# A change to a kernel

A Trainium2 kernel in raw Bass. Each change is traced through the code before it is run; then its result is given, and at the end why.

## The inputs

From the reference program:

~~~python
kernel_name = 'mk_adaln_ffn_d2_seqx_r8_12a081'
~~~

The reference program's inputs, by name, type and shape:

~~~text
x: float32 [8, 128, 512]
itok_B_2_6: int32 [8]
itok_B_0_23: int32 [8]
L0_cond_W_gate: float32 [1376, 512]
L0_cond_W_up: float32 [1376, 512]
L0_cond_W_down: float32 [512, 1376]
L0_cond_A_gate: float32 [1, 16, 16, 512]
L0_cond_B_gate: float32 [1, 16, 1376, 16]
L0_cond_A_up: float32 [1, 16, 16, 512]
L0_cond_B_up: float32 [1, 16, 1376, 16]
L0_cond_A_down: float32 [1, 16, 16, 1376]
L0_cond_B_down: float32 [1, 16, 512, 16]
L0_ffn_gate_w: float32 [1792, 512]
L0_ffn_gate_su: float32 [1792, 4]
L0_ffn_gate_sv: float32 [4, 512]
L0_ffn_up_w: float32 [1792, 512]
L0_ffn_up_su: float32 [1792, 4]
L0_ffn_up_sv: float32 [4, 512]
L0_ffn_down_w: float32 [512, 1792]
L0_ffn_down_su: float32 [512, 4]
L0_ffn_down_sv: float32 [4, 1792]
L1_cond_W: float32 [512, 512]
L1_cond_b: float32 [512]
L1_cond_lora_As: float32 [32, 512, 16]
L1_cond_lora_Bs: float32 [32, 16, 512]
L1_ffn_gate_q: int32 [1792, 512]
L1_ffn_gate_s: float32 [1792, 4]
L1_ffn_up_q: int32 [1792, 512]
L1_ffn_up_s: float32 [1792, 4]
L1_ffn_down_q: int32 [512, 1792]
L1_ffn_down_s: float32 [512, 14]
~~~

## The kernel

This version passes the check below. Parts that the changes do not touch are left out, as marked.

~~~python
from collections import namedtuple
from contextlib import ExitStack
import concourse.bass as bass
from concourse import mybir
F32 = mybir.dt.float32
F32R = mybir.dt.float32r
I32 = mybir.dt.int32
ALU = mybir.AluOpType
ACT = mybir.ActivationFunctionType
P = 128
H = 512
HK = H // P
TOK = 1024
CT = 512
CH = TOK // CT
NB = 8
BC = NB // CH
R = 16
RB = BC * R
# ... lines 20 to 22 left out
NKD = (F0 + P - 1) // P
SR = 4
# ... lines 25 to 33 left out
CUT = 6
BA = CUT * 2 * P
BB = 2 * F0 + H - BA
BP = 2 * P
NBP = NKD + H // BP
PAIRS = NB // 2
PT = TOK // PAIRS
PR = 2 * R
assert 4 * PR == P
WARM = 12
Phase = namedtuple("Phase", "name kind layer part tiles first t0 s0 g0 d0 m0 raw0 loads prep")
def plan_phases():
# ... lines 46 to 57 left out
    phases = []
    for name, kind, layer, part, tiles, first, loads, prep in steps:
# ... lines 60 to 62 left out
        phases.append(Phase(name, kind, layer, part, tiles, first, t0, s0, g0, d0, m0, tuple(raw0), loads, prep))
# ... lines 64 to 73 left out
    return phases
Group = namedtuple("Group", "n name k by m ea ev")
def plan_groups():
    gate_up = [("g", 0, "a"), ("g", 1, "v"), ("u", 0, "a"), ("g", 2, "v"), ("u", 1, "v"), ("u", 2, "a"), ("u", 3, "v"), ("g", 3, "v")]
    groups = []
    def add(n, name, k, by):
        last = groups[-1] if groups else None
        ea, ev = (last.ea, last.ev) if last else (0, 0)
# ... lines 82 to 95 left out
def adaln_ffn(nc, d, out):
    phases = plan_phases()
    following = dict(zip(phases, phases[1:]))
    groups = plan_groups()
    group_of = {(g.n, g.name, g.k): g for g in groups}
    named = {ph.name: ph for ph in phases}
    with ExitStack() as ctx:
        at = {}
        def place(name, shape, dt, offset):
            return nc.alloc_sbuf_tensor_at(name, shape, dt, offset=offset)
# ... lines 106 to 108 left out
        def sem(name):
            return ctx.enter_context(nc.semaphore(name))
        KB = 1024
        at["top"] = (nc.sbuf_base + 63) // 64 * 64
        for name, size in (("h", 32 * KB), ("xp", 16 * KB), ("act_hi", ACT_TILES * 4 * KB), ("act_lo", ACT_TILES * 4 * KB),
                           ("w", 24 * KB), ("gated", 4 * KB), ("lora0", 11 * KB + BB * PAIRS * 4),
                           ("t", 8 * KB), ("t_hi", 4 * KB), ("mask", 2 * KB), ("pack", 4 * (F1 + 3 * H)), ("lora_b1", 8 * KB), ("small", 896)):
            region(name, size)
        h_hi = place("h_hi", [P, HK, TOK], F32R, at["h"])
        h_lo = place("h_lo", [P, HK, TOK], F32R, at["h"] + 16 * KB)
        xp = place("xp", [P, HK, TOK], F32, at["xp"])
        act_hi = place("act_hi", [P, ACT_TILES, TOK], F32R, at["act_hi"])
        act_lo = place("act_lo", [P, ACT_TILES, TOK], F32R, at["act_lo"])
# ... lines 122 to 125 left out
        warm = place("warm", [P, CT], F32R, at["gated"])
        a_dn = place("a_dn", [P, NKD, CH, 2 * RB], F32R, at["lora0"])
        b_rows = place("b_rows", [P, PAIRS, BB], F32R, at["lora0"] + 11 * KB)
        b_raw = place("b_raw", [P, PAIRS, BB], F32, at["lora0"] + 11 * KB)
        y_hi = place("y_hi", [P, HK, TOK], F32R, at["lora0"])
        y_lo = place("y_lo", [P, HK, TOK], F32R, at["lora0"] + 16 * KB)
# ... lines 132 to 138 left out
        x_hi, x_lo = ({n: place(f"x{n}_{part}", [P, HK // 2, CT], F32R, x_at[n] + 4 * KB * at_half) for n in x_at}
                      for at_half, part in enumerate(("hi", "lo")))
        x_total = {n: place(f"x{n}_total", [P, HK // 2, CT], F32, x_at[n] + 4 * KB) for n in (6, 4, 3, 1, 7)}
        w7_hi, w7_lo = ([place(f"w7_{part}{s}", [P, 7 * 2 * P], F32R, place_of) for s, place_of in enumerate(places)]
                        for part, places in (("hi", (at["lora0"], at["w"])), ("lo", (at["lora_b1"], at["w"] + 7 * KB))))
        w_raw_first = place("w_raw_first", [P, WT], F32, x_at[7])
        w7_total = [place(f"w7_total{s}", [P, 7 * 2 * P], F32, place_of) for s, place_of in enumerate((at["lora_b1"], at["w"] + 7 * KB))]
        spare = [[at["gated"], at["gated"] + 2 * KB] + [at["t"] + 2 * KB * n for n in range(4)],
                 [at["t_hi"], at["t_hi"] + 2 * KB, at["lora0"] + 7 * KB, at["lora0"] + 9 * KB, at["lora0"] + 35 * KB, at["w"] + 14 * KB]]
        m2_copy, diff, part_sum, up0, gate0, gate1 = ([place(f"{name}_{s}", [P, CT], F32, spare[s][n]) for s in range(2)]
                                                      for n, name in enumerate(("m2_copy", "diff", "part_sum", "up0", "gate0", "gate1")))
# ... lines 150 to 155 stand in the diff
        last_q = place("last_q", [P, ACT_TILES * P], I32, at["act_hi"] + 24 * KB)
        last_f = place("last_f", [P, ACT_TILES * P], F32, at["act_hi"] + 20 * KB)
        s_wide = place("s_wide", [P, P * ACT_TILES], F32, at["lora0"] + 12 * KB)
        s_row = nc.dram_tensor("s_row", (1, P * ACT_TILES), F32, kind="Internal").ap()
        last_cut = 4 * P
        last_hi, last_lo = ([place(f"last_{part}{n}", [P, size], F32R, where) for n, (size, where) in
                             enumerate(zip((last_cut, ACT_TILES * P - last_cut), places))]
                            for part, places in (("hi", (at["w"] + 10 * KB, at["w"] + 14 * KB)), ("lo", (at["lora0"] + 36 * KB, at["mask"]))))
        down_sum = place("down_sum", [P, 3, TOK], F32, at["t"])
        down_more = [place(f"down_more{n}", [P, TOK], F32, x) for n, x in enumerate((at["lora_b1"], at["lora_b1"] + 4 * KB, at["h"] + 28 * KB))]
# ... lines 166 to 171 left out
        pack_raw = place("pack_raw", [P, PACK], F32, at["xp"] + 4 * NB * NKD * R)
        a_gu_raw = place("a_gu_raw", [P, NB, HK * 2 * R], F32, at["act_hi"] + 20 * KB)
        a_gu_hi = place("a_gu_hi", [P, HK, CH, 2, BC, R], F32R, at["act_lo"] + 16 * KB)
        a_gu_lo = place("a_gu_lo", [P, HK, CH, 2, BC, R], F32R, at["act_lo"] + 20 * KB)
        b_hi = place("b_hi", [P, 2, PAIRS, BP], F32R, at["lora_b1"])
        short_hi = place("short_hi", [P, H], F32R, at["act_lo"] + 24 * KB)
        short_part = place("short_part", [P, H], F32, at["act_lo"] + 26 * KB)
        small = at["small"]
        ids0 = place("ids0", [1, NB], I32, small)
# ... lines 181 to 186 stand in the diff
        s_down = place("s_down", [P, HK * NT1], F32, small + 672)
        assert small + 896 <= nc.sbuf_usable_end
        ps_gates, ps_ups, ps_downs = (ctx.enter_context(nc.psum_tensor(f"ps_{n}", [P, TOK], F32)) for n in ("gate", "up", "down"))
        ps_m = ctx.enter_context(nc.psum_tensor("ps_m", [P, WT], F32))
        ps_gate, ps_up, ps_down = ([ps[:, c * CT:(c + 1) * CT] for c in range(CH)] for ps in (ps_gates, ps_ups, ps_downs))
        group_banks = [ps_gates, ps_m, ps_downs, ps_ups]
        seven_banks = [(ps_up[0], ps_gate[1], ps_gate[0]), (ps_down[1], ps_down[0], ps_up[1])]
        raw_in, first_raw_in = [sem(f"raw_in{s}") for s in range(2)], sem("first_raw_in")
        warm_zero = sem("warm_zero")
# ... lines 196 to 198 left out
        x_again = sem("x_again")
        ids_in = [sem(f"ids_in{layer}") for layer in range(2)]
        bias_in, s_in = sem("bias_in"), sem("s_in")
        a_gu_in, b_in = ([sem(f"{n}{c}") for c in range(CH)] for n in ("a_gu_in", "b_in"))
        a_dn_in, b_again_in = sem("a_dn_in"), sem("b_again_in")
        a1_in, b1_in = sem("a1_in"), sem("b1_in")
        pack_zero, pack_in = sem("pack_zero"), sem("pack_in")
        mask_step, mask_ready = sem("mask_step"), sem("mask_ready")
        rows_ready = sem("rows_ready")
# ... lines 208 to 214 stand in the diff
        m_ready = sem("m_ready")
        w_prod = sem("w_prod")
        w_hi_done, w_ready = sem("w_hi_done"), sem("w_ready")
        gate_ready, up_ready = sem("gate_ready"), sem("up_ready")
        silu_done, prod_done = sem("silu_done"), sem("prod_done")
        act_hi_done, act_ready = sem("act_hi_done"), sem("act_ready")
        down_ready = sem("down_ready")
        x_summed, x_hi_done, x_ready = sem("x_summed"), sem("x_hi_done"), sem("x_ready")
        w_summed, piece_hi_done, piece_ready = sem("w_summed"), sem("piece_hi_done"), sem("piece_ready")
# ... lines 224 to 242 left out
        t_hi_rows, t_lo_rows_done = sem("t_hi_rows"), sem("t_lo_rows_done")
        out_done = sem("out_done")
        def chunk(c):
            return slice(c * CT, (c + 1) * CT)
# ... lines 247 to 256 left out
        def columns(ph):
            return WT if ph.kind == "gate_up" else k_count(ph) * P
        def slot(ph, jj, i):
            return (ph.s0 + jj) % 2
        def raw_count(ph, i, jj):
            return ph.raw0[slot(ph, jj, i)] + 16 * ph.loads * (i + jj // 2 + 1)
        def b_piece(ph, j):
            return ph.first + j
        def piece_cols(p):
            start = (p if p < CUT else p - CUT) * BP
# ... lines 267 to 272 stand in the diff
            p = {"cond gate/up a": j + 2, "cond down a": CUT + j - 1, "cond gate/up b": CUT + j + 3}[ph.name]
            first, last = (3, CUT) if ph.name == "cond gate/up a" else (CUT, NBP)
            return p if first <= p < last else None
        def pair_tokens(pair):
            return slice(pair * PT, (pair + 1) * PT)
        def quarter(n):
            return slice(n * PR, (n + 1) * PR)
        def unit_banks(ph, i, jj, c):
            if ph is phases[0] and isinstance(i, int) and 2 * i + jj == 1:
                return [ps[:, :] for ps in ps_down] if c == 0 else [ps_m[:, chunk(g)] for g in range(2)]
# ... lines 283 to 317 left out
        def tile_steps(eng, ph, step, in_loop=True, peeled=0):
# ... lines 319 to 339 left out
        def is_seven(ph):
            return ph is not None and ph.layer == "ffn0" and ph.kind == "gate_up"
# ... lines 342 to 355 left out
        def x_part(operand, k):
            return operand[:, :, :] if k is None else operand[:, k, :]
        def x_block(half, c, k=None):
            start = half * HK // 2
            return xp[:, start:start + HK // 2, chunk(c)] if k is None else xp[:, start + k, chunk(c)]
# ... lines 361 to 364 left out
        def ready_together(ph, i, jj):
            return ph is phases[0] and 2 * i + jj < 2
        def first_phase_weights(prepare, j, slot_free=lambda count: None):
            first = phases[0]
# ... lines 369 to 377 left out
        def load_b(eng, b, part, done):
            e = eng.value_load(ids0[0:1, b:b + 1], min_val=0, max_val=d["b0"].shape[0] - 1)
            row = 3 * PR + b % 2 * R
            n, start = (BA, 0) if part == 0 else (BB, BA)
            eng.dma_start(b_raw[row:row + R, b // 2, 0:n],
# ... lines 383 to 385 left out
        def _(sp):
# ... lines 387 to 427 left out
            load_tile(phases[0], 0, 1)
# ... lines 429 to 431 left out
            for ph in phases:
# ... lines 433 to 441 left out
                    sp.dma_start(s_wide[:, :], s_row.to_broadcast([P, P * ACT_TILES])).then_inc(s_wide_in, 16)
                if ph.name == "ffn0 down a":
                    col = (HK - 1) * NT1 + ACT_TILES
                    sp.dma_start(s_row.rearrange("a (p k) -> (a p) k", k=ACT_TILES),
                                 d["ffn1_down_s"][:, col:col + ACT_TILES]).then_inc(s_row_in, 16)
                    sp.wait_ge(x_ready, len(x_pieces))
                    sp.dma_start(xp[:, :, :], d["x"].rearrange("k p n -> p k n")).then_inc(x_again, 16)
                unloaded = 0
                if ph is phases[0]:
# ... lines 451 to 456 stand in the diff
                pairs = ph.tiles // 2
                if ph.kind == "gate_up":
                    with sp.Fori(unloaded, pairs) as i:
                        load_tile(ph, i, 0)
                        load_tile(ph, i, 1)
                    if ph.tiles % 2:
                        load_tile(ph, pairs, 0)
                else:
                    for o in range(ph.tiles):
# ... lines 466 to 469 left out
                        if ph.name == "cond down b" and o == 1:
                            sp.wait_ge(b_ready, NBP)
# ... lines 472 to 491 left out
            sp.dma_start(out[HK - 1][:, CT + CT // 2:TOK], xp[:, HK - 1, CT + CT // 2:TOK]).then_inc(out_done, 16)
            sp.wait_ge(out_done, 16 * (CH * HK + 1))
        @block.gpsimd
        def _(pool):
# ... lines 496 to 520 left out
            for q in range(3):
                for v in range(4):
                    row = 32 * q + SR * v
                    pool.dma_start(pack_raw[row:row + SR, :], d["factors"][q]).then_inc(pack_in, 16)
# ... lines 525 to 528 left out
            def seven_sums(ph, j):
                q = tile_of(ph, j)
                raw, low = seven_raw(ph, j), w7_total[j % 2]
# ... lines 532 to 535 left out
                half = raw.rearrange("p (r h n) -> p r h n", r=2, h=2)
                nc.gpsimd.tensor_tensor(low[:, pieces[1]].rearrange("p (r n) -> p r n", r=2), half[:, :, 0],
                                        half[:, 0:1, 1].to_broadcast([P, 2, 2 * P]), ALU.add).then_inc(w_summed, 1)
                nc.gpsimd.tensor_tensor(low[:, 12 * P:14 * P], raw[:, 4 * P:6 * P], raw[:, 6 * P:8 * P], ALU.add).then_inc(w_summed, 1)
                nc.gpsimd.tensor_tensor(low[:, 8 * P:12 * P], raw[:, 0:4 * P], raw[:, 4 * P:8 * P], ALU.subtract).then_inc(w_summed, 1)
# ... lines 541 to 558 left out
            for b in range(NB):
                e = pool.value_load(ids1[0:1, b:b + 1], min_val=0, max_val=d["a1"].shape[0] - 1)
                pool.dma_start(a1_raw[:, b, :], d["a1"][ds(e, 1)].rearrange("a p n -> (a p) n")).then_inc(a1_in, 16)
                row = 3 * PR + b % 2 * R
                pool.dma_start(b1_raw[row:row + R, b // 2, :], d["b1"][ds(e, 1)].rearrange("a r n -> (a r) n")).then_inc(b1_in, 16)
# ... lines 564 to 599 left out
        def _(act):
            def integers(n):
                cols = slice(0, stored_columns(n))
                act.wait_ge(int_in[int_slot(n)], 16 * (n // 2 + 1))
                if n == 0:
                    act.wait_ge(m_ready, sum(p.tiles for p in phases if p.prep == "scale"))
                if n > 2:
                    act.wait_ge(group_ready, last_group(n - 3) + 1)
                nc.scalar.activation(w_q[:, n % 3, cols], w_int[:, int_slot(n), cols], ACT.Copy).then_inc(int_done, 1)
            def tile_hi(ph, i, jj):
# ... lines 610 to 614 left out
                nc.scalar.activation(w_hi[:, s, n], w_raw[:, s, n], ACT.Copy).then_inc(w_hi_done, 1)
            def hi_of_b(p):
                cols = piece_cols(p)
                n = cols.stop - cols.start
                if p == 0:
                    for c in range(CH):
                        act.wait_ge(b_in[c], 16 * BC)
                elif p > 1:
                    act.wait_ge(b_ready, p - 1)
                if p == CUT:
                    act.wait_ge(b_again_in, 16 * NB)
# ... lines 626 to 640 stand in the diff
            def hi_of_b1(pair):
                act.wait_ge(b1_in, 16 * NB)
                raw = b1_raw[quarter(3), pair, :]
                nc.scalar.activation(b1_hi[quarter(3), pair, :], raw, ACT.Copy)
                nc.scalar.activation(b1_rows[quarter(0), pair, :], raw, ACT.Copy)
                nc.scalar.activation(b1_rows[quarter(2), pair, :], raw, ACT.Copy).then_inc(b1_hi_done, 1)
            def hi_of_a1():
                act.wait_ge(a1_in, 16 * NB)
                for c in range(CH):
                    nc.scalar.activation(a1[:, :, c, 0:RB].rearrange("p k (b r) -> p k b r", r=R),
                                         a1_raw[:, c * BC:(c + 1) * BC, :].rearrange("p b (k r) -> p k b r", r=R),
                                         ACT.Copy).then_inc(a1_hi_done, 1)
            def hi_of_a_dn():
                act.wait_ge(a_dn_in, 16 * 2 * NB)
                for c in range(CH):
                    for rows, k0, k1 in ((P, 0, NKD - 1), (F0_TAIL, NKD - 1, NKD)):
                        nc.scalar.activation(a_dn[0:rows, k0:k1, c, 0:RB].rearrange("p k (b r) -> p k b r", r=R),
                                             a_dn_raw[0:rows, c * BC:(c + 1) * BC, k0 * R:k1 * R].rearrange("p b (k r) -> p k b r", r=R),
                                             ACT.Copy).then_inc(a_dn_hi_done, 1)
            def hi_of_pack():
                act.wait_ge(pack_in, 16 * 12)
                nc.scalar.activation(pack_long[:, :], pack_raw[:, 0:F1], ACT.Copy).then_inc(pack_hi_done, 1)
                nc.scalar.activation(short_hi[:, :], pack_raw[:, F1:PACK], ACT.Copy).then_inc(pack_hi_done, 1)
            def gate_up_tile(ph, i, jj):
                m = widths(ph, i, jj)
                for c in range(CH):
# ... lines 667 to 670 left out
                    nc.scalar.activation(gated[0:m, c, :], unit_banks(ph, i, jj, c)[0][0:m, :], ACT.Silu).then_inc(silu_done, 1)
# ... lines 672 to 676 left out
            def gate_up_hi(ph, i, jj, c):
                m = widths(ph, i, jj)
                act.wait_ge(prod_done, ph.g0 + CH * (2 * i + jj) + c + 1)
                nc.scalar.activation(act_hi[0:m, ds(2 * i + jj, 1), chunk(c)].rearrange("p a n -> p (a n)"),
                                     gated[0:m, c, :], ACT.Copy).then_inc(act_hi_done, 1)
            def unit_silu(u):
                part, j = divmod(u, ACT_TILES)
                act.wait_ge(dve_read, group_of[part * (ACT_TILES + HK) + j, "g", 3].ev)
                nc.scalar.activation(gate_sum[:, u % 4, :], gate_sum[:, u % 4, :], ACT.Silu).then_inc(gate_done, 1)
            def unit_hi(u):
                for c in range(CH):
                    act.wait_ge(half_done[c], u + 1)
                nc.scalar.activation(act_hi[:, u % ACT_TILES, :], gate_sum[:, u % 4, :], ACT.Copy).then_inc(unit_hi_done, 1)
            def scaled(g, out_):
                act.wait_ge(group_ready, g.m + 1)
                nc.scalar.activation(out_, group_bank(g), ACT.Copy, scale=group_scale(g)).then_inc(act_read, 1)
# ... lines 693 to 708 left out
            def group_down(n, part, o):
                m, last = HK * part + o, ACT_TILES * (part + 1) - 1
# ... lines 711 to 713 left out
                if o == 1:
                    unit_hi(last)
                scaled(group_of[n, "d", 2], down_more[m % 3][:, :])
                if o == 0:
                    unit_silu(last)
# ... lines 719 to 723 left out
            def last_weights_hi():
                for part in range(2):
                    act.wait_ge(last_scaled, 1)
                    nc.scalar.activation(last_hi[part][:, :], last_f[:, last_part(part)], ACT.Copy).then_inc(last_hi_done, 1)
            def x_high(n, k):
# ... lines 729 to 734 left out
                nc.scalar.activation(x_part(x_hi[n], k), x_value(n, k), ACT.Copy, scale=-1.0 if n == 7 else 1.0).then_inc(x_hi_done, 1)
            def m2_to_sbuf(q):
                act.wait_ge(seven_done, seven_count(q, 2))
                nc.scalar.activation(m2_copy[q % ACT_TILES % 2][:, :], seven_banks[q % ACT_TILES % 2][2][:, :], ACT.Copy).then_inc(m2_copied, 1)
            def piece_hi(ph, j, piece):
# ... lines 740 to 749 left out
                nc.scalar.activation(w7_hi[j % 2][:, pieces[piece]], value, ACT.Copy).then_inc(done, 1)
            def seven_act_hi(ph, j, c):
                act.wait_ge(prod_done, products_done(ph, j) + c + 1)
                value = (up0, gate1)[c][j % 2]
                nc.scalar.activation(act_hi[:, j, chunk(c)], value[:, :], ACT.Copy).then_inc(act_hi_done, 1)
            def seven_tile(ph, j, nxt):
# ... lines 756 to 762 left out
                if nxt is ph:
# ... lines 764 to 767 left out
                nc.scalar.activation(gate0[j % 2][:, :], bank[:, :], ACT.Silu).then_inc(gate0_silu, 1)
                if q == 0:
                    piece_hi(ph, j + 1, 1)
                if nxt is ph:
# ... lines 772 to 775 left out
                nc.scalar.activation(gate1[j % 2][:, :], gate1[j % 2][:, :], ACT.Silu).then_inc(gate1_silu, 1)
                if nxt is not ph:
                    for c in range(CH):
                        seven_act_hi(ph, j, c)
            def down_tile(ph, o, chunks=range(CH)):
                for c in chunks:
                    if ph.name == "ffn0 down b":
                        act.wait_ge(sum_done, ph.d0 + CH * o + c + 1)
                        nc.scalar.activation(h_hi[:, o, chunk(c)], xp[:, o, chunk(c)], ACT.Copy).then_inc(h_hi_done, 1)
                    elif ph.name == "cond1":
                        act.wait_ge(sum_done, ph.d0 + CH * o + c + 1)
                        nc.scalar.activation(y_hi[:, o, chunk(c)], gated[:, c, :], ACT.Copy).then_inc(h_hi_done, 1)
            def small_t(base, scale):
                for c in range(CH):
                    act.wait_ge(t_sums, base + c + 1)
                    nc.scalar.activation(gated[0:RB, c, :], ps_m[RB:2 * RB, chunk(c)], ACT.Copy, scale=scale).then_inc(t_lo_rows, 1)
                    if base == CH and c == 0:
                        for piece in range(2):
# ... lines 794 to 799 stand in the diff
                    act.wait_ge(w_first_in[item[1]], 16)
                    nc.scalar.activation(w_hi[:, 0, half], w_raw[:, 0, half], ACT.Copy).then_inc(start_hi, 1)
                else:
                    _, c, k = item
                    act.wait_ge(x_in[c][k], 16)
                    nc.scalar.activation(h_hi[:, k, chunk(c)], xp[:, k, chunk(c)], ACT.Copy).then_inc(start_hi, 1)
            for c in range(CH):
                act.wait_ge(a_gu_in[c], 16 * BC)
                for g in range(2):
# ... lines 809 to 820 stand in the diff
                    if has_adapters(ph):
                        adapters_step(ph, 2 * i + jj)
                        return
                    if is_seven(ph):
                        seven_tile(ph, 2 * i + jj, nxt)
                        return
                    if nxt is not None and ph.kind == "gate_up" and ph is not phases[0] and (not isinstance(i, int) or 2 * i + jj > 0):
                        act.wait_ge(up_ready, ph.g0 + CH * (2 * i + jj))
                    if ph is phases[0]:
# ... lines 830 to 833 left out
                    elif nxt is not None:
# ... lines 835 to 848 left out
                def adapters_step(ph, o):
# ... lines 850 to 855 left out
                    if ph.name == "cond1" and o == 0:
                        act.wait_ge(last_in, 16)
                        nc.scalar.activation(last_f[:, :], last_q[:, :], ACT.Copy).then_inc(last_f_done, 1)
# ... lines 859 to 875 left out
                def between_tiles(ph, j):
                    p = next_piece(ph, j)
                    if p is not None:
                        hi_of_b(p)
                    if ph is phases[0] and j == 3:
                        hi_of_a_dn()
                    if ph is phases[0] and j == 4:
# ... lines 883 to 911 left out
        def _(dve):
# ... lines 913 to 917 left out
            def lo(out_, value, hi):
                return nc.vector.tensor_tensor(out_, value, hi.bitcast(F32), ALU.subtract)
            def tile_product(ph, i, jj):
                s, n = slot(ph, jj, i), columns(ph)
                dve.wait_ge(raw_in[s], raw_count(ph, i, jj))
                dve.wait_ge(m_ready, ph.m0 + 2 * i + jj + 1)
                nc.vector.tensor_tensor(w_raw[:, s, 0:n], w_raw[:, s, 0:n], ps_m[:, 0:n], ALU.mult).then_inc(w_prod, 1)
            def tile_lo(ph, i, jj):
                s, n = slot(ph, jj, i), slice(0, columns(ph))
                dve.wait_ge(w_hi_done, ph.t0 + 2 * i + jj)
                lo(w_lo[:, s, n], w_raw[:, s, n], w_hi[:, s, n]).then_inc(w_ready, 1)
            def lo_of_b(p):
                cols = piece_cols(p)
# ... lines 931 to 945 stand in the diff
                dve.wait_ge(b1_hi_done, pair + 1)
                raw, hi = b1_raw[quarter(3), pair, :], b1_hi[quarter(3), pair, :]
                lo(b1_rows[quarter(1), pair, :], raw, hi).then_inc(b1_step, 1)
                dve.wait_ge(b1_step, pair + 1)
                lo(b1_rows[quarter(3), pair, :], raw, hi).then_inc(b1_ready, 1)
            def lo_of_a1():
                for c in range(CH):
                    dve.wait_ge(a1_hi_done, c + 1)
                    hi, low = (a1[:, :, c, x * RB:(x + 1) * RB].rearrange("p k (b r) -> p k b r", r=R) for x in range(2))
                    lo(low, a1_raw[:, c * BC:(c + 1) * BC, :].rearrange("p b (k r) -> p k b r", r=R), hi).then_inc(a1_ready, 1)
            def lo_of_a_dn():
                n = 0
                for c in range(CH):
                    for rows, k0, k1 in ((P, 0, NKD - 1), (F0_TAIL, NKD - 1, NKD)):
                        n += 1
                        dve.wait_ge(a_dn_hi_done, n)
                        hi, low = (a_dn[0:rows, k0:k1, c, x * RB:(x + 1) * RB].rearrange("p k (b r) -> p k b r", r=R) for x in range(2))
                        lo(low, a_dn_raw[0:rows, c * BC:(c + 1) * BC, k0 * R:k1 * R].rearrange("p b (k r) -> p k b r", r=R),
                           hi).then_inc(a_dn_ready, 1)
            def pack_rows():
                dve.wait_ge(rows_ready, 1)
                link(nc.vector.tensor_scalar(row_id[:, 1:2], row_id[:, 0:1], 2, 1, ALU.logical_shift_right, ALU.bitwise_and))
                link(nc.vector.tensor_scalar(row_id[:, 2:3], row_id[:, 0:1], 3, 1, ALU.logical_shift_right, ALU.bitwise_and))
                link(nc.vector.tensor_scalar(row_id[:, 3:4], row_id[:, 0:1], 5, None, ALU.logical_shift_right))
                link(nc.vector.tensor_copy(sel[:, 0:1], row_id[:, 1:2]))
                link(nc.vector.tensor_copy(sel[:, 2:3], row_id[:, 2:3]))
                link(nc.vector.tensor_copy(sel[:, 10:11], row_id[:, 3:4]))
                for a in (0, 2):
                    link(nc.vector.tensor_scalar(sel[:, a + 1:a + 2], sel[:, a:a + 1], -2.0, 1.0, ALU.mult, ALU.add))
                for q in range(3):
                    link(nc.vector.tensor_scalar(sel[:, 11:12], sel[:, 10:11], float(q), None, ALU.is_equal))
                    for a in range(2):
                        link(nc.vector.tensor_tensor(sel[:, 4 + 2 * q + a:5 + 2 * q + a], sel[:, 2 + a:3 + a], sel[:, 11:12], ALU.mult))
# ... lines 979 to 1004 left out
            def gate_up_lo(ph, i, jj, c):
                m, j = widths(ph, i, jj), ds(2 * i + jj, 1)
                dve.wait_ge(act_hi_done, ph.g0 + CH * (2 * i + jj) + c + 1)
                lo(act_lo[0:m, j, chunk(c)].rearrange("p a n -> p (a n)"), gated[0:m, c, :],
# ... lines 1009 to 1049 left out
            def last_tile(n, m):
# ... lines 1051 to 1055 left out
                for k, before, to in ((3, 2, here), (4, 1, both), (5, 3, here), (6, 4, both)):
                    dve.wait_ge(dve_read, group_of[n, "l", before].ev)
                    added(group_of[n, "l", k], to).then_inc(dve_read, 1)
# ... lines 1059 to 1069 left out
            def last_weights_lo():
                for part in range(2):
                    dve.wait_ge(last_hi_done, part + 1)
                    lo(last_lo[part][:, :], last_f[:, last_part(part)], last_hi[part][:, :]).then_inc(last_ready, 1)
# ... lines 1074 to 1079 left out
            def x_low(n, k):
                dve.wait_ge(x_hi_done, x_count(n, k))
                low, value, hi = x_part(x_lo[n], k), x_value(n, k), x_part(x_hi[n], k)
                if n == 7:
                    nc.vector.scalar_tensor_tensor(out=low, in0=value, scalar=-1.0, in1=hi.bitcast(F32),
                                                   op0=ALU.mult, op1=ALU.subtract).then_inc(x_ready, 1)
                else:
                    lo(low, value, hi).then_inc(x_ready, 1)
            def piece_lo(ph, j, piece):
# ... lines 1089 to 1094 left out
                lo(w7_lo[j % 2][:, cols], value, w7_hi[j % 2][:, cols]).then_inc(w_ready if piece == 2 else piece_ready, 1)
            def block_sums(ph, j, part):
                raw, low = seven_raw(ph, j), w7_total[j % 2]
                half = raw.rearrange("p (r h n) -> p r h n", r=2, h=2)
# ... lines 1099 to 1101 left out
                elif part == 1:
                    nc.vector.tensor_tensor(low[:, 12 * P:14 * P], raw[:, 4 * P:6 * P], raw[:, 6 * P:8 * P], ALU.add).then_inc(w_summed, 1)
                else:
                    nc.vector.tensor_tensor(low[:, 8 * P:12 * P], raw[:, 0:4 * P], raw[:, 4 * P:8 * P], ALU.subtract).then_inc(w_summed, 1)
            def first_weights(ph):
                dve.wait_ge(first_raw_in, 16)
                dve.wait_ge(m_ready, 1)
                raw = w_raw_first[:, :]
                nc.vector.tensor_tensor(raw, raw, ps_gates[:, :], ALU.mult).then_inc(w_prod, 1)
# ... lines 1111 to 1136 left out
            def seven_tile(ph, j, nxt):
# ... lines 1138 to 1141 left out
                if nxt is not ph:
# ... lines 1143 to 1151 left out
                if nxt is ph:
# ... lines 1153 to 1156 left out
                if nxt is ph:
# ... lines 1158 to 1165 left out
                if nxt is ph:
# ... lines 1167 to 1175 left out
                if nxt is not ph:
                    seven_products(ph, j)
            def down_tile(ph, o, chunks=range(CH)):
# ... lines 1179 to 1190 left out
                for c in range(CH):
                    here = xp[:, o, chunk(c)]
                    hs = h_seen(ph) + CH * o + c + 1
                    if ph.name == "ffn0 down b":
                        dve.wait_ge(h_hi_done, hs)
                        lo(h_lo[:, o, chunk(c)], here, h_hi[:, o, chunk(c)]).then_inc(h_ready, 1)
                    elif ph.name == "cond1":
                        dve.wait_ge(h_hi_done, hs)
                        lo(y_lo[:, o, chunk(c)], gated[:, c, :], y_hi[:, o, chunk(c)]).then_inc(h_ready, 1)
            def small_t(base, scale):
# ... lines 1201 to 1209 left out
                for c in range(CH):
                    lo_of_t(base, c, 1)
            nc.vector.memset(warm[:, :].bitcast(F32), 0.0).then_inc(warm_zero, 1)
            for n, item in enumerate(start):
                dve.wait_ge(start_hi, n + 1)
                if item[0] == "w":
                    half = slice(item[1] * HK * P, (item[1] + 1) * HK * P)
                    lo(w_lo[:, 0, half], w_raw[:, 0, half], w_hi[:, 0, half]).then_inc(start_lo, 1)
                else:
                    _, c, k = item
                    lo(h_lo[:, k, chunk(c)], xp[:, k, chunk(c)], h_hi[:, k, chunk(c)]).then_inc(start_lo, 1)
            for c in range(CH):
                for g in range(2):
                    dve.wait_ge(a_gu_hi_done, 2 * c + g + 1)
# ... lines 1224 to 1241 stand in the diff
                    dve.wait_ge(x_again, 16)
                if ph.name == "cond1":
                    dve.wait_ge(bias_in, 16)
                def step(i, jj, nxt, ni, njj, ph=ph):
                    if has_adapters(ph):
                        adapters_step(ph, 2 * i + jj)
                        return
                    if is_seven(ph):
                        seven_tile(ph, 2 * i + jj, nxt)
                        return
                    if nxt is not None and nxt.prep != "split":
                        tile_product(nxt, ni, njj)
                    if ph is phases[0]:
# ... lines 1255 to 1258 left out
                    elif nxt is not None:
# ... lines 1260 to 1311 left out
                        x_low(3, 1)
                        x_low(1, 1)
                        x_low(5, 1)
                        x_sum(7, 0)
                        x_sum(7, 1)
                        seven_diff(nxt, 0)
                        x_low(7, 0)
                        x_low(7, 1)
                def between_tiles(ph, j):
# ... lines 1321 to 1326 stand in the diff
                        pack_long_factors()
                    if ph is phases[0] and j == 5:
                        pack_short_factors()
                tile_steps(dve, ph, step, in_loop=False)
            dve.wait_ge(s_in, 16 * 4)
            for part in range(2):
                n = part * (ACT_TILES + HK)
                for j in range(ACT_TILES):
                    group_tile(n + j, ACT_TILES * part + j, j > 0)
# ... lines 1336 to 1348 left out
        def _(pe):
            def sums(ps, m, s, col, ks, rhs_hi, rhs_lo, rows=lambda k: P, before=lambda k: None, start=True, stop=False):
                last = None
                for n, k in enumerate(ks):
                    before(k)
                    r = rows(k)
# ... lines 1355 to 1357 left out
                    last = nc.tensor.matmul(ps[0:m, :], w_lo[0:r, s, cols], rhs_hi(k, r), start=False,
                                            stop=stop and n == len(ks) - 1)
                return last
            def adapters(ps, m, b, col, g, c):
                for half in range(2):
                    pair = 2 * c + half
                    last = nc.tensor.matmul(ps[0:m, pair_tokens(half)], b[:, pair, col:col + m], t_rows[:, g, pair_tokens(pair)],
                                            start=False, stop=half == 1)
                return last
            def adapter_t(c, a_cols, ks, rhs_hi, rhs_lo, rows=lambda k: P, start=True, stop=True):
                last = None
                for n, k in enumerate(ks):
                    r = rows(k)
                    nc.tensor.matmul(ps_m[:, chunk(c)], a_cols(k)[0:r, :], rhs_hi(k, r), start=start and n == 0, stop=False)
                    last = nc.tensor.matmul(ps_m[:, chunk(c)], a_cols(k)[0:r, :], rhs_lo(k, r), start=False,
                                            stop=stop and n == len(ks) - 1)
                return last
            def scales(ph, i, jj, ps=ps_m):
# ... lines 1376 to 1380 left out
                last = None
                if ph.kind == "gate_up":
                    for g in range(2):
                        for k in range(HK):
                            q = g * HK + k
                            last = nc.tensor.matmul(ps[:, q * P:(q + 1) * P], pack_short[:, g, k * P:(k + 1) * P],
                                                    pack_long[:, ds((ph.first + 2 * i + jj) * P, P)], start=True, stop=True)
                else:
                    o = 2 * i + jj
                    for k in range(k_count(ph)):
                        last = nc.tensor.matmul(ps[:, k * P:(k + 1) * P], pack_long[:, (ph.first + k) * P:(ph.first + k + 1) * P],
                                                pack_short[:, 2, o * P:(o + 1) * P], start=True, stop=True)
                last.then_inc(m_ready, 1)
            def gate_up_tile(ph, i, jj):
                s, m = slot(ph, jj, i), widths(ph, i, jj)
                pe.wait_ge(w_ready, ph.t0 + 2 * i + jj)
                for c in range(CH):
                    n = ph.g0 + CH * (2 * i + jj) + c
                    for g, (ps, read, ready) in enumerate(((ps_gate, silu_done, gate_ready), (ps_up, prod_done, up_ready))):
                        if not isinstance(i, int) or n >= CH:
                            pe.wait_ge(read, n - 3 if ph is phases[0] and 2 * i + jj == 2 else n - 1)
# ... lines 1402 to 1404 left out
                        last = sums(ps[c], m, s, g * HK * P, range(HK), lambda k, r, c=c: h_hi[0:r, k, chunk(c)],
                                    lambda k, r, c=c: h_lo[0:r, k, chunk(c)], before=input_ready, stop=ph.layer != "cond")
                        if ph.layer == "cond":
                            last = gate_up_adapters(ps[c], m, ph, 2 * i + jj, g, c)
                        last.then_inc(ready, 1)
            def seven_free(q, n):
                before = bank_before(q)
                if n == 2 and before is not None:
                    pe.wait_ge(up0_done, before + 1)
                elif n == 3 and before is not None:
                    pe.wait_ge(prod_done, products_done(named["cond1"], 0) - CH * (2 * ACT_TILES - before - 1))
                elif n == 1 and before is not None:
# ... lines 1417 to 1427 left out
            def seven_tile(ph, j):
# ... lines 1429 to 1434 left out
                for n in seven_order(q):
# ... lines 1436 to 1438 left out
                        pe.wait_ge(w_ready, ph.t0 + j)
                    seven_free(q, n)
                    more = n in (4, 5, 7) or n == 6 and q > 0
                    for k in range(HK // 2):
                        if q == 0:
                            pe.wait_ge(x_ready, x_count(n, k))
                        cols = slice(seven_cols(n) + k * P, seven_cols(n) + (k + 1) * P)
                        nc.tensor.matmul(banks[n][:, :], w7_hi[s][:, cols], x_hi[n][:, k, :], start=not more and k == 0, stop=False, skip_group_check=more)
                        nc.tensor.matmul(banks[n][:, :], w7_hi[s][:, cols], x_lo[n][:, k, :], start=False, stop=False, skip_group_check=more)
# ... lines 1448 to 1456 stand in the diff
                for g, ps in enumerate(unit_banks(ph, 0, j, c)):
                    def input_ready(k, c=c, g=g):
                        if j == 0:
                            pe.wait_ge(start_lo, max(started("w", g), started("x", c, k)))
                    last = sums(ps, P, s, g * HK * P, range(HK), lambda k, r, c=c: h_hi[:, k, chunk(c)],
                                lambda k, r, c=c: h_lo[:, k, chunk(c)], before=input_ready)
                if j == 0:
                    last.then_inc(base_done, 1)
            def first_tiles(ph):
                for c in range(CH):
                    unit_base(ph, 0, c)
                for c in range(CH):
                    pe.wait_ge(a_gu_ready, 2 * (c + 1))
                    for k in range(HK):
                        a_h, a_l = (a[:, k, c].rearrange("p g b r -> p (g b r)") for a in (a_gu_hi, a_gu_lo))
                        for n, (a, x) in enumerate(((a_h, h_hi), (a_h, h_lo), (a_l, h_hi))):
                            last = nc.tensor.matmul(ps_m[:, chunk(c)], a, x[:, k, chunk(c)], start=k == 0 and n == 0,
                                                    stop=k == HK - 1 and n == 2)
                    last.then_inc(t_sums, 1)
# ... lines 1476 to 1485 left out
            def group(g, hi, lo):
                bank, col = group_bank(g), (g.k + HK * (g.name == "u")) * P
                weights = w_q[:, g.n % 3, col:col + P]
                for c in range(CH):
                    nc.tensor.matmul(bank[:, chunk(c)], weights, hi[:, chunk(c)], start=True, stop=False)
                    last = nc.tensor.matmul(bank[:, chunk(c)], weights, lo[:, chunk(c)], start=False, stop=True)
                last.then_inc(group_ready, 1)
# ... lines 1493 to 1496 left out
            def last_rest():
                bank = last_bank(ACT_TILES)
                pe.wait_ge(last_ready, 2)
                for k in range(ACT_TILES):
                    part = int(k * P >= last_cut)
                    cols = slice(k * P - part * last_cut, (k + 1) * P - part * last_cut)
                    hi, low = (act[:, k, chunk(1)] for act in (act_hi, act_lo))
                    nc.tensor.matmul(bank, last_hi[part][:, cols], hi, start=k == 0, stop=False)
                    nc.tensor.matmul(bank, last_hi[part][:, cols], low, start=False, stop=False)
                    last = nc.tensor.matmul(bank, last_lo[part][:, cols], hi, start=False, stop=k == ACT_TILES - 1)
                last.then_inc(rest_ready, 1)
# ... lines 1508 to 1517 left out
            def down_base(ph, o, c):
# ... lines 1519 to 1536 left out
                hi, lo = (h_hi, h_lo) if ph.layer == "cond1" else (act_hi, act_lo)
                return sums(down_bank(ph, o, c), P, s, 0, ks, lambda k, r: hi[0:r, k, chunk(c)],
                            lambda k, r: lo[0:r, k, chunk(c)], rows=lambda k: k_rows(ph, k), before=input_ready,
                            stop=not has_adapters(ph))
            def down_adapters(ph, o, c):
                if ph.name == "cond1":
                    pe.wait_ge(b1_ready, PAIRS)
                    pe.wait_ge(t_hi_rows, 2 * CH + c + 1)
                    pe.wait_ge(t_lo_rows_done, 2 * CH + c + 1)
                    return adapters(down_bank(ph, o, c), P, b1_rows, o * P, 0, c)
                pe.wait_ge(b_ready, NBP)
                pe.wait_ge(t_hi_rows, CH + c + 1)
                pe.wait_ge(t_lo_rows_done, CH + c + 1)
# ... lines 1550 to 1558 left out
            def t_down(ph, c):
# ... lines 1560 to 1562 left out
                last = adapter_t(c, lambda k: a_dn[:, ph.first + k, c, :], ks, lambda k, r: act_hi[0:r, k, chunk(c)],
                                 lambda k, r: act_lo[0:r, k, chunk(c)], rows=lambda k: k_rows(ph, k), start=ph.part == 0, stop=ph.part == 1)
                if ph.part == 1:
                    last.then_inc(t_sums, 1)
            pe.wait_ge(warm_zero, 1)
            for n in range(WARM):
                nc.tensor.matmul(ps_m[:, 0:CT], warm[:, 0:P], warm[:, :], start=n == 0, stop=n == WARM - 1)
            for ph in phases:
                def step(i, jj, nxt, ni, njj, ph=ph):
                    if nxt is not None and nxt.prep == "scale" and not has_adapters(ph) and (ph.name, 2 * i + jj) != ("ffn0 gate/up a", 0):
# ... lines 1573 to 1579 left out
                    if ph is phases[0] and 2 * i + jj == 0:
                        first_tiles(ph)
                        return
                    if ph is phases[0] and 2 * i + jj == 1:
# ... lines 1584 to 1635 left out
def _lay_out(i):
# ... lines 1637 to 1661 left out
    arrays = {
        "x": i["x"].reshape(TOK, H).T.reshape(HK, P, TOK),
# ... lines 1664 to 1689 left out
def kernel(**inputs):
# ... lines 1691 to 1696 left out
    out = nc.dram_tensor("out_t", (HK, P, TOK), F32, kind="ExternalOutput").ap()
# ... lines 1698 to 1700 left out
    return np.ascontiguousarray(got.reshape(H, TOK).T.reshape(NB, TOK // NB, H))
~~~

## The check

Each version is built for the chip and then run in the instruction-level simulator with its race detector on. The run must end, and the outputs must be finite and agree with the reference within bounds. A version can fail by a data race, a semaphore race, a deadlock, NaN or inf, wrong values, a read of memory that it has not written, or a refusal by the build. The simulator fills memory that was never written with NaN and refuses most reads of bytes that still belong to an earlier tile.

## Change 1, to the kernel above

~~~diff
--- before.py
+++ after.py
@@ -150,6 +150,7 @@
         b_down = place("b_down", [P, PAIRS, H], F32R, at["act_hi"] + 20 * KB)
         t_hi = place("t_hi", [P, CH, CT], F32R, at["t_hi"])
         t_rows = place("t_rows", [P, 2, TOK], F32R, at["t"])
+        t_bits = place("t_bits", [P, 2, TOK], F32, at["t"])
         gate_sum = place("gate_sum", [P, 4, TOK], F32, at["h"])
         up_sum = place("up_sum", [P, 3, TOK], F32, at["h"] + 16 * KB)
         up_more = place("up_more", [P, 2, TOK], F32, at["w"])
@@ -181,6 +182,7 @@
         ids1 = place("ids1", [1, NB], I32, small + 32)
         bias = place("bias", [P, HK], F32, small + 64)
         row_id = place("row_id", [P, 4], I32, small + 96)
+        silu_first = place("silu_first", [P, 1], F32, small + 192)
         sel = place("sel", [P, 12], F32, small + 128)
         s_group = place("s_group", [P, NT1, HK + 2], F32, small + 192)
         s_up = place("s_up", [P, 2, NT1], F32, small + 544)
@@ -208,7 +210,8 @@
         sel_step = sem("sel_step")
         a_gu_hi_done, a_gu_ready = sem("a_gu_hi_done"), sem("a_gu_ready")
         a_dn_hi_done, a_dn_ready = sem("a_dn_hi_done"), sem("a_dn_ready")
-        b_hi_done, b_step, b_ready = sem("b_hi_done"), sem("b_step"), sem("b_ready")
+        b_hi_done, b_step, b_ready, b_copied = sem("b_hi_done"), sem("b_step"), sem("b_ready"), sem("b_copied")
+        t_copied = [sem(f"t_copied{c}") for c in range(CH)]
         a1_hi_done, a1_ready = sem("a1_hi_done"), sem("a1_ready")
         b1_hi_done, b1_step, b1_ready = sem("b1_hi_done"), sem("b1_step"), sem("b1_ready")
         pack_hi_done, pack_step, pack_ready = sem("pack_hi_done"), sem("pack_step"), sem("pack_ready")
@@ -267,6 +270,8 @@
             if p >= NKD:
                 start -= 2 * (P - F0_TAIL)
             return slice(start, start + (2 * F0_TAIL if p == NKD - 1 else BP))
+        def by_copy(p):
+            return p < 3
         def piece_rows(p):
             return (b_rows, piece_cols(p)) if p < NKD else (b_down, slice((p - NKD) * BP, (p - NKD + 1) * BP))
         def next_piece(ph, j):
@@ -451,6 +456,15 @@
                     for j in range(2, 4):
                         load_tile(ph, j // 2, j % 2)
                     unloaded = 2
+                    for c in range(CH):
+                        sp.wait_ge(t_hi_rows, c + 1)
+                        sp.dma_start(t_bits[quarter(1), :, chunk(c)], t_bits[quarter(0), :, chunk(c)]).then_inc(t_copied[c], 16)
+                        sp.wait_ge(t_lo_rows_done, c + 1)
+                        sp.dma_start(t_bits[quarter(3), :, chunk(c)], t_bits[quarter(2), :, chunk(c)]).then_inc(t_copied[c], 16)
+                    for p in range(NBP):
+                        if by_copy(p):
+                            sp.wait_ge(b_ready, p + 1)
+                            sp.dma_start(b_raw[2 * PR:4 * PR, :, piece_cols(p)], b_raw[0:2 * PR, :, piece_cols(p)]).then_inc(b_copied, 16)
                 if ph.name == "ffn0 gate/up a":
                     load_tile(ph, 0, 1)
                     unloaded = 1
@@ -626,15 +640,17 @@
                 raw = b_raw[quarter(3), :, cols]
                 rows, to = piece_rows(p)
                 nc.scalar.activation(b_hi[quarter(3), p % 2, :, 0:n], raw, ACT.Copy)
-                nc.scalar.activation(rows[quarter(0), :, to], raw, ACT.Copy)
-                nc.scalar.activation(rows[quarter(2), :, to], raw, ACT.Copy).then_inc(b_hi_done, 1)
+                last = nc.scalar.activation(rows[quarter(0), :, to], raw, ACT.Copy)
+                if not by_copy(p):
+                    last = nc.scalar.activation(rows[quarter(2), :, to], raw, ACT.Copy)
+                last.then_inc(b_hi_done, 1)
             def hi_of_t(base, c, nets):
                 n = nets * RB
                 act.wait_ge(t_masked, base + c + 1)
                 nc.scalar.activation(t_hi[0:n, c, :], gated[0:n, c, :], ACT.Copy).then_inc(t_hi_done, 1)
                 for g in range(nets):
                     for half in range(2):
-                        for row in (0, 1):
+                        for row in (0, 1) if nets == 1 else (0,):
                             last = nc.scalar.activation(t_rows[quarter(row), g, pair_tokens(2 * c + half)],
                                                         gated[quarter(2 * g + half), c, pair_tokens(half)], ACT.Copy)
                 last.then_inc(t_hi_rows, 1)
@@ -794,6 +810,8 @@
                             piece_hi(named["ffn0 gate/up a"], 0, piece)
                 for c in range(CH):
                     hi_of_t(base, c, 1)
+            act.wait_ge(warm_zero, 1)
+            nc.scalar.activation(silu_first[:, :], warm[:, 0:1].bitcast(F32), ACT.Silu)
             for item in start:
                 if item[0] == "w":
                     half = slice(item[1] * HK * P, (item[1] + 1) * HK * P)
@@ -809,12 +827,12 @@
                     nc.scalar.activation(a_gu_hi[:, :, c, g], a_gu_raw[:, c * BC:(c + 1) * BC, :].rearrange(
                         "p b (k g r) -> p g k b r", g=2, r=R)[:, g], ACT.Copy).then_inc(a_gu_hi_done, 1)
             tile_hi(phases[0], 0, 1)
+            for c in range(CH):
+                hi_of_t(0, c, 2)
             hi_of_b(0)
+            hi_of_b(1)
             act.wait_ge(base_done, CH)
             tile_hi(phases[0], 1, 0)
-            for c in range(CH):
-                hi_of_t(0, c, 2)
-            hi_of_b(1)
             hi_of_b(2)
             for ph in phases:
                 def step(i, jj, nxt, ni, njj, ph=ph):
@@ -931,15 +949,18 @@
                 dve.wait_ge(b_hi_done, p + 1)
                 raw, hi = b_raw[quarter(3), :, cols], b_hi[quarter(3), p % 2, :, 0:cols.stop - cols.start]
                 rows, to = piece_rows(p)
+                if by_copy(p):
+                    lo(rows[quarter(1), :, to], raw, hi).then_inc(b_ready, 1)
+                    return
                 lo(rows[quarter(1), :, to], raw, hi).then_inc(b_step, 1)
-                dve.wait_ge(b_step, p + 1)
+                dve.wait_ge(b_step, p + 1 - sum(by_copy(n) for n in range(p)))
                 lo(rows[quarter(3), :, to], raw, hi).then_inc(b_ready, 1)
             def lo_of_t(base, c, nets):
                 dve.wait_ge(t_hi_done, base + c + 1)
                 for g in range(nets):
                     for half in range(2):
                         rows, cols = quarter(2 * g + half), pair_tokens(half)
-                        for row in (2, 3):
+                        for row in (2, 3) if nets == 1 else (2,):
                             last = lo(t_rows[quarter(row), g, pair_tokens(2 * c + half)], gated[rows, c, cols], t_hi[rows, c, cols])
                 last.then_inc(t_lo_rows_done, 1)
             def lo_of_b1(pair):
@@ -1224,18 +1245,15 @@
                     lo(a_gu_lo[:, :, c, g], a_gu_raw[:, c * BC:(c + 1) * BC, :].rearrange("p b (k g r) -> p g k b r", g=2, r=R)[:, g],
                        a_gu_hi[:, :, c, g]).then_inc(a_gu_ready, 1)
             tile_lo(phases[0], 0, 1)
-            pack_rows()
             dve.wait_ge(mask_ready, 2)
             for c in range(CH):
                 dve.wait_ge(t_sums, c + 1)
                 nc.vector.scalar_tensor_tensor(out=gated[:, c, :], in0=ps_m[:, chunk(c)], scalar=0.5, in1=seg_mask[:, :],
                                                op0=ALU.mult, op1=ALU.mult).then_inc(t_masked, 1)
-                if c == 0:
-                    lo_of_b(0)
+                lo_of_t(0, c, 2)
+            lo_of_b(0)
+            lo_of_b(1)
             tile_lo(phases[0], 1, 0)
-            for c in range(CH):
-                lo_of_t(0, c, 2)
-            lo_of_b(1)
             lo_of_b(2)
             for ph in phases:
                 if ph.name == "ffn0 down a":
@@ -1321,6 +1339,8 @@
                     p = next_piece(ph, j)
                     if p is not None:
                         lo_of_b(p)
+                    if ph is phases[0] and j == 2:
+                        pack_rows()
                     if ph is phases[0] and j == 3:
                         lo_of_a_dn()
                     if ph is phases[0] and j == 4:
@@ -1448,9 +1468,11 @@
                         last = nc.tensor.matmul(banks[n][:, :], w7_lo[s][:, cols], x_hi[n][:, k, :], start=False, stop=k == 1, skip_group_check=more)
                     last.then_inc(seven_done, 1)
             def gate_up_adapters(ps, m, ph, j, g, c):
-                pe.wait_ge(t_hi_rows, c + 1)
-                pe.wait_ge(t_lo_rows_done, c + 1)
-                pe.wait_ge(b_ready, b_piece(ph, j) + 1)
+                pe.wait_ge(t_copied[c], 16 * 2)
+                if by_copy(b_piece(ph, j)):
+                    pe.wait_ge(b_copied, 16 * (b_piece(ph, j) + 1))
+                else:
+                    pe.wait_ge(b_ready, b_piece(ph, j) + 1)
                 return adapters(ps, m, b_rows, piece_cols(b_piece(ph, j)).start + g * m, g, c)
             def unit_base(ph, j, c):
                 s = slot(ph, j, 0)
~~~

### Trace

1. Hunks in diff order.
 - `t_bits`: F32 name over `t_rows` at `at["t"]`.
 - `silu_first`: [P,1] F32 at `small + 192`, the start of `s_group`.
 - Semaphores: one `b_copied`; a list `t_copied[0..1]`.
 - `by_copy(p)`: true for pieces 0, 1, 2.
 - SP: in phase 0, four `t_bits` DMAs and three `b_raw` DMAs.
 - `hi_of_b`: no quarter 2 write for copied pieces. `hi_of_t`: with two nets only row 0.
 - ACT: an early Silu into `silu_first`; `hi_of_t(0, c, 2)` moves before `hi_of_b(0)` and `hi_of_b(1)`.
 - DVE: `lo_of_b` ends after quarter 1 for copied pieces; `lo_of_t` writes only row 2 with two nets; its calls move earlier; `pack_rows` moves to j == 2.
 - PE: `gate_up_adapters` waits on `t_copied[c]` at 32 and on `b_copied` at 16*(piece+1), or on `b_ready`.

2. `t_bits` bytes. PR = 32, so `quarter(0)` is rows 0–31. `hi_of_t` writes row quarter 0 for g = 0, 1 and for pairs 2c and 2c+1, 256 tokens each. For c = 0 that is columns 0–511, exactly `chunk(0)`; c = 1 gives 512–1023. Then `t_hi_rows` reaches c+1, SP passes `sp.wait_ge(t_hi_rows, c + 1)` and copies quarter 0 to 1. `lo_of_t` fills quarter 2 and SP copies it to 3. The old code wrote the same values into 1 and 3. Are source and destination both F32? Yes, both through `t_bits`, so the HWDGE DMA casts nothing. Contents are right.

3. `t_copied` counts. Each c has two DMAs, each adding 16, and the PE waits for `16 * 2`. Could a mixture satisfy 32 early? The total on `t_copied[c]` is 32 and the only wait is the total, so every engine of both copies must have finished. That closes. The PE no longer waits on `t_hi_rows` or `t_lo_rows_done` here, but the SP waited on both before issuing the DMAs, so quarters 0 and 2 are ordered through them.

4. `b_raw` bytes. `b_rows` and `b_raw` have the same address; raw data arrives in quarter 3 (`row = 3 * PR + b % 2 * R`). For p = 0, ACT writes `b_hi` quarter 3 and rows quarter 0, and increments `b_hi_done`. DVE writes quarter 1 from raw minus hi, then `b_ready`. Does the copy overwrite raw too soon? SP waits `b_ready >= p + 1`, which follows both the ACT reads and the DVE read of raw. The copy then takes rows 0–63 to rows 64–127, making quarter 2 = hi and quarter 3 = lo, as before. Piece columns 0–255, 256–511 and 512–767 are disjoint. No overlap fault.

5. `b_step` and `b_ready` counts. For p = 3 the wait is 4 − 3 = 1, and piece 3 is the first to increment `b_step`. For p = 5 it is 6 − 3 = 3, and for p = 6 it is 4. These match. `b_ready` still rises once per piece, so the wait for p − 1 in `hi_of_b` holds with the two `b_hi` slots.

6. Could SP deadlock? It must pass `b_ready >= 3` before loading tile 4. DVE order: `tile_lo(0, 1)`, masks and `lo_of_t`, `lo_of_b(0)`, `lo_of_b(1)`, `tile_lo(1, 0)`, `lo_of_b(2)`. `tile_lo(1, 0)` needs tile 2, which SP loads in `for j in range(2, 4)` before its new waits. ACT reaches `tile_hi(1, 0)` after `base_done >= 2`, raised by `unit_base(ph, 0, c)`, which needs no adapters. `t_masked` needs `t_sums`, raised in `first_tiles` from `a_gu_ready`, earlier on DVE. ACT's `hi_of_t(0, 0, 2)` and DVE's `lo_of_t(0, 0, 2)` alternate: `t_masked` 1, `t_hi_done` 1, then `t_masked` 2. No printed cycle; the waits inside `load_tile` are left out.

7. `b_copied` counts. The SP loop is:
 `sp.wait_ge(b_ready, p + 1)` then `sp.dma_start(...).then_inc(b_copied, 16)`.
 For p = 0 it issues after `b_ready` 1, p = 1 after 2, p = 2 after 3. Nothing in the loop waits on `b_copied`. The PE waits 16 for piece 0, 32 for piece 1, 48 for piece 2. Can copies 0 and 1 be in flight together when the wait for 16 is pending? `b_ready` 2 comes from DVE's `lo_of_b(1)`, issued directly after `lo_of_b(0)`; ACT's `hi_of_b(1)` has no wait on the copy. So DMA 1 may issue while DMA 0 is unfinished.
 The Trainium skill's DMA page says that 16 engines post their +1 independently, and that a cumulative wait on one semaphore shared by two DMAs in flight can pass before the first has landed. Here the outer dimension is 64 rows, so k = 16 by the page's rule. Twelve increments of copy 0 and four of copy 1 satisfy `b_copied >= 16`. The same holds for 32 with copies 1 and 2.
 Does using the one SP queue close it? No: the same page says completion is not FIFO per issuing engine. Does a further PE wait close it? The branch has `b_copied` alone; `t_copied[c]` concerns other DMAs. Only the wait for 48 is the total. This is a wait that different increments can meet, and the PE could read quarters 2 and 3 of piece 0 before they land.

8. `silu_first`. `sel` ends at 128 + 48 = 176, and `s_group` begins at 192, so the four bytes are `s_group`'s first. ACT's write comes early, and nothing reads `silu_first`. Does the DMA that fills `s_group` come after it in order? That issue point and its waits are left out, so a data race is possible but not shown. The Silu's input is `warm`, zeroed before `warm_zero`, so it is written. `warm` lies on `gated`; DVE's first `gated` write follows `t_sums`, which follows `a_gu_hi_done`, raised by later ACT instructions in its strict FIFO. That closes.

9. `pack_rows` at j == 2. Its results in `sel` feed the factor packing; `pack_long_factors` follows in a later `between_tiles` call on the same DVE queue, with `pack_short_factors` at j == 5. Producer still precedes consumers. The `sel_step` arithmetic inside `link` is not printed.

10. `gated` reuse. Phase 0's Silu overwrites `gated` after ACT sees the gate results, which follow the PE adapters, which follow `t_copied[c]` and so `t_lo_rows_done`. DVE's reads of `gated` are complete by then. Reload of `b_raw` for the later pieces must follow the PE reads of pieces 0 to 5, which now follow the copies; its waits are not printed.

11. Weighing. Values, slots and counts of the rearranged work agree. The fault shown by printed lines is `b_copied`: three unfenced DMAs on one semaphore, with intermediate waits at 16 and 32 whose increments are interchangeable. It is met at the first adapter matmul of phase 0. The `silu_first` overlap with `s_group` is the second, unproven candidate and would be a data race. The forecast is that the race detector reports a semaphore race on `b_copied`.

Verdict before the run: it fails with a semaphore race (chance of passing: 17 in 100).

### Result

The version read memory that it had not written, or went out of bounds.

~~~text
RuntimeError: Attempt to read data for sbuf tensor t_bits_110 (id: 67) accessed memory that's potentially conflicting with
  - t_rows_109 (line 105, 
~~~

## Trying a fix

The message refuses a read through `t_bits_110` because its bytes conflict with `t_rows_109`; "line 105" belongs to `t_rows_109`, and the rest is cut. `hi_of_t` writes quarter 0 and `lo_of_t` quarter 2 through `t_rows`, and the change's SP copies read them through a second tensor, `t_bits`. Step 2 compared bytes and dtypes, not tensor ownership. The three `b_raw` copies slip alike: they read quarters written through `b_rows`, and the PE reads their output through `b_rows`. Each copy must name the tensor of its producer and consumer. `bitcast(F32)` on both sides does so and keeps the SP DMA from casting, as F32R names would not. The fault of step 7 is also real: copies 0 and 1 can both raise `b_copied` before the wait for 16 is met, so each copy must follow its predecessor's completion.

~~~diff
--- before.py
+++ after.py
@@ -151,5 +151,4 @@
         t_hi = place("t_hi", [P, CH, CT], F32R, at["t_hi"])
         t_rows = place("t_rows", [P, 2, TOK], F32R, at["t"])
-        t_bits = place("t_bits", [P, 2, TOK], F32, at["t"])
         gate_sum = place("gate_sum", [P, 4, TOK], F32, at["h"])
         up_sum = place("up_sum", [P, 3, TOK], F32, at["h"] + 16 * KB)
@@ -459,11 +458,12 @@
                     for c in range(CH):
                         sp.wait_ge(t_hi_rows, c + 1)
-                        sp.dma_start(t_bits[quarter(1), :, chunk(c)], t_bits[quarter(0), :, chunk(c)]).then_inc(t_copied[c], 16)
+                        sp.dma_start(t_rows[quarter(1), :, chunk(c)].bitcast(F32), t_rows[quarter(0), :, chunk(c)].bitcast(F32)).then_inc(t_copied[c], 16)
                         sp.wait_ge(t_lo_rows_done, c + 1)
-                        sp.dma_start(t_bits[quarter(3), :, chunk(c)], t_bits[quarter(2), :, chunk(c)]).then_inc(t_copied[c], 16)
+                        sp.dma_start(t_rows[quarter(3), :, chunk(c)].bitcast(F32), t_rows[quarter(2), :, chunk(c)].bitcast(F32)).then_inc(t_copied[c], 16)
                     for p in range(NBP):
                         if by_copy(p):
                             sp.wait_ge(b_ready, p + 1)
-                            sp.dma_start(b_raw[2 * PR:4 * PR, :, piece_cols(p)], b_raw[0:2 * PR, :, piece_cols(p)]).then_inc(b_copied, 16)
+                            sp.wait_ge(b_copied, 16 * p)
+                            sp.dma_start(b_rows[2 * PR:4 * PR, :, piece_cols(p)].bitcast(F32), b_rows[0:2 * PR, :, piece_cols(p)].bitcast(F32)).then_inc(b_copied, 16)
                 if ph.name == "ffn0 gate/up a":
                     load_tile(ph, 0, 1)
~~~

All reads and writes of the copied quarters now name `t_rows` or `b_rows`, with F32 on both sides of each DMA. The added wait orders the increments of copies 1 and 2 after those counted for the earlier pieces, and it depends only on copies already issued, so it adds no cycle. Two risks remain: the build may dislike an F32 DMA into an F32R matmul operand, though `warm` is also filled through a bitcast, and `silu_first` still overlaps `s_group`, whose load is not printed. Chance of passing: 66 in 100.

The patched version passed the check.

The run confirms the patch as a whole on the simulator; it was not run on a chip. The bitcasts mend tensor naming and only quiet the check, since the bytes copied are the same; the untested-alone wait cures the `b_copied` hazard and gives up overlap between those copies. "must follow its predecessor's completion" is too strong: one semaphore per piece also serves. "All reads and writes of the copied quarters now name" is false: `raw = b_raw[quarter(3), :, cols]` remains.

## Why change 1 failed

The deciding rule comes from the message and the check: placed bytes belong to the tensor that wrote them, and most reads under another placed name are refused even when semaphores order them. Before the change, compute writes through `t_rows` and `b_rows` filled all four quarters, and the PE read them under those names.

For the reported read a chip would see only an address, and the semaphores order it, so only the checker objects.

The second fault, `b_copied`, is a chip hazard by the Trainium skill's DMA page. It was read from the code and no run reported it. An increment that a wait did not count is safe when it is ordered after the wait or after the increments that the wait counted. Copy 1's increments were ordered after neither copy 0's nor the PE wait for 16; `sp.wait_ge(b_copied, 16 * p)` orders them after copy 0's.

The trace in hindsight. Step 2 went wrong. It noted that both DMA operands go "through `t_bits`" and closed with "Contents are right", without asking which name had written the source quarters. Step 4 repeated the omission for `b_rows` and `b_raw`. Step 11 carried it forward, and its forecast of a semaphore race was wrong for this run.

Step 7's finding stands as a second fault by the DMA page's rule. The failing run stopped at the earlier read and did not test it. The patched version does not have it, since SP waits for each earlier copy before it issues the next. Step 8's `silu_first` overlap remains in the patched version, and the passing check reported no race there.

To carry over. When a change adds a second placed name over existing bytes, or reads through one already there (a `bitcast` of the writing tensor is not one), list for each new read the name under which those bytes were last written; where it differs, expect this simulator to refuse the read even if semaphores order it.
